# Binarized convolution, patch attention and gated experts over 32 images

A Trainium2 kernel in raw Bass, and a series of changes to it. Each change is traced through the code, then its result is given.

A preamble turns all 32 images through PSUM for statistics and lets the vector engine prepare weights and constants, with small products from the tensor, scalar and gpsimd engines. Then every engine runs the same `walk`: a `PRELUDE` for image 0, a first pass, a loop of two passes per trip, and two closing passes. Each pass follows one `plan` of steps that mixes the previous, current and next image. PSUM serves as two ring slots of two banks each and two `misc` slots in banks 4 and 5, which the tensor engine fills and the vector and scalar engines empty. Semaphores, most of them with a fixed number of increments per image, order all of it, and `slot_free` holds the tensor engine until the reader of a slot's earlier contents is done.

## The inputs

The reference program's inputs, by name, type and shape:

~~~text
x: float32 [32, 56, 56, 32]
L0_conv_gamma: float32 [32]
L0_conv_beta: float32 [32]
L0_conv_W: float32 [3, 3, 32, 32]
L1_attn_mask: bool [4, 1024]
L1_attn_wq_w: float32 [512, 32]
L1_attn_wq_b: float32 [512]
L1_attn_wk_w: float32 [512, 32]
L1_attn_wk_b: float32 [512]
L1_attn_wv_w: float32 [512, 32]
L1_attn_wv_b: float32 [512]
L1_attn_dense_w: float32 [32, 512]
L1_attn_dense_b: float32 [32]
L1_ffn_router_w: float32 [32, 8]
L1_ffn_router_b: float32 [8]
L1_ffn_expert_w: float32 [8, 32, 32]
L1_ffn_expert_b: float32 [8, 32]
~~~

## The kernel

This version passes the check below. Parts that the changes do not touch are left out, as marked.

~~~python
from contextlib import ExitStack
import concourse.bass as bass
import numpy as np
from concourse import mybir
F32 = mybir.dt.float32
F16 = mybir.dt.float16
BF16 = mybir.dt.bfloat16
ALU = mybir.AluOpType
ACT = mybir.ActivationFunctionType
AX_X = mybir.AxisListType.X
B, HW, C = 32, 56, 32
HEADS, EXPERTS = 16, 8
PR = HW // 2
G = 4
TILES = 7
YL = PR // TILES
PT = YL * PR
SLOTS = TILES * G
PATCHES = TILES * PT
TOKENS = HW * HW
DH = HEADS * C
CH = DH // 128
HPC = HEADS // CH
PITCH = PR + 2
HALF = (4, 3)
COL = [(0, 4 * PT), (4 * PT, 7 * PT)]
LN_EPS, GN_EPS, BN_EPS = 1e-5, 1e-5, 1e-3
DEN_EPS = 1e-5
SHIFT = 2.0 ** -22
def consts():
# ... lines 31 to 54 left out
    first = np.tile(np.arange(EXPERTS, 0, -1, dtype=np.float32), (PT, SLOTS))
# ... lines 56 to 61 left out
def _taps():
    for gi in range(G):
        for go in range(G):
            for i in range(2):
                for j in range(2):
                    kh = 2 * i + 1 - gi // 2 - go // 2
                    kw = 2 * j + 1 - gi % 2 - go % 2
                    if 0 <= kh <= 2 and 0 <= kw <= 2:
                        yield kh, kw, gi, i, j, go
class Img:
    def __init__(self, t, c):
        self.t, self.c = t, c
    def at(self, per, off=0):
        return self.c * per + off if self.t is None else self.t * (2 * per) + (self.c * per + off)
    @property
    def par(self):
        return self.c % 2
RING = {"K": 14, "R": 14, "Q": 14, "G": 2, "LG": 1, "F": 7}
MISC = {"XT": 2, "CV": 2, "XC": 2, "ZT": 4, "SU": 2, "T2": 4, "ZU": 4}
def plan(prev, cur, nxt):
    out = []
    def add(kind, d, n=0):
        if {-1: prev, 0: cur, 1: nxt}[d]:
            out.append((kind, d, n))
# ... lines 86 to 142 left out
PRELUDE = [("XT", 0), ("XT", 1), ("CV", 0), ("CV", 1), ("XC", 0), ("XC", 1), ("SM1", 0), ("PN1", 0), ("XH1", 0),
           ("PL1", 0), ("CS", 0), ("ZT", 0), ("ZT", 1), ("ZT", 2), ("ZT", 3)]
def walk(eng, step):
    def run(steps, t, i):
        done = []
        for kind, d, n in steps:
            m = Img(t, i + d)
            step(kind, m, n, done, Img(t, i))
            done.append((kind, m, n))
    run([(k, 1, n) for k, n in PRELUDE], None, -1)
    run(plan(False, True, True), None, 0)
    with eng.Fori(0, (B - 2) // 2) as t:
        run(plan(True, True, True), t, 1)
        run(plan(True, True, True), t, 2)
    run(plan(True, True, False), None, B - 1)
    run(plan(True, False, False), None, B)
def build(nc, x, gamma, beta, conv_taps, conv_rows, wq, wk, wv, wd, wd_b, we, eyec, mean4, pair, dsum, sel,
          p2c, tabdc, tabnc, tabkc, firstc, validc, out):
    ctx = ExitStack()
    with ctx:
        def sb(name, shape, dt=F32):
            return ctx.enter_context(nc.sbuf_tensor(name, shape, dt))
        def sem(name):
            return ctx.enter_context(nc.semaphore(name))
# ... lines 167 to 239 left out
        ps = ctx.enter_context(nc.psum_tensor("ps", [128, 8, 512], F32))
        def ring(s):
            return ps[:, 2 * s:2 * s + 2, :]
        def misc(s):
            return ps[:, 4 + s, :]
# ... lines 245 to 282 left out
        den_made = sem("den_made")
        recip_made = sem("recip_made")
        rhigh_made = sem("rhigh_made")
        r_made = sem("r_made")
        qr_made = sem("qr_made")
        t1b_made = sem("t1b_made")
# ... lines 289 to 291 left out
        gate_made = sem("gate_made")
        prod_made = sem("prod_made")
        pool_add = sem("pool_add")
        ffn_made = sem("ffn_made")
        out_made = sem("out_made")
        def wait(eng, s, v):
            if not isinstance(v, int) or v > 0:
                eng.wait_ge(s, v)
        def ring_no(done, it):
            n = sum(k in RING for k, _, _ in done)
            if it.t is None and it.c <= 0:
                return n % 2, n
            return n % 2, it.at(52, n - 22)
        def misc_no(done, it):
            n = sum(k in MISC for k, _, _ in done)
            if it.t is None and it.c <= 0:
                base = 0 if it.c < 0 else 10
                return n % 2, n + base
            return n % 2, it.at(20, n + (2 if it.t is not None or it.c < B else -8))
        def nd_no(done, it):
            n = sum(k == "NM" or (k == "DN" and j in (3, 6)) for k, _, j in done)
            return n if it.t is None and it.c == 0 else it.at(6, n - 4)
        READ = {"K": (k_made, 14), "R": (qr_made, 14), "Q": (q_made, 14), "G": (g_made, 2), "LG": (route_step, 18),
                "F": (prod_made, 7), "XT": (xres_made, 2), "CV": (t1_made, 2), "XC": (xc_made[0], 2),
                "ZT": (z_made[0], 4), "SU": (den_made, 2), "T2": (t2_made, 4), "ZU": (z_made[1], 4)}
        block = ctx.enter_context(nc.Block())
        @block.sync
        def _(sp):
            sp.dma_start(eye_center[:, :], eyec).then_inc(eye_in, 16)
            for dst, src in ((mean4_sb[:, :], mean4), (views["rows"], conv_rows),
                             (small[:, 0:1], gamma), (small[:, 1:2], beta), (small[:, 2:3], wd_b)):
                sp.dma_start(dst, src).then_inc(consts_in, 16)
            x4 = x.rearrange("(q b) h w c -> q b (h w c)", b=4).rearrange("q b (p f) -> q p b f", p=PT)
            def stage_load(q, k, turned):
                wait(sp, stage_turned, turned)
                sp.dma_start(stage[k], q).then_inc(stage_in[k], 16)
            for k in range(2):
                stage_load(x4[k], k, 0)
            for dst, src in ((pair_sb[:, :], pair), (dsum_sb[:, :], dsum), (views["taps"], conv_taps),
                             (views["valid"], validc), (views["wqa"], wq[0]), (wqb_s, wq[1]), (views["wka"], wk[0]),
                             (wkb_s, wk[1]), (views["wea"], we[0]), (web_s, we[1]), (wva_s, wv[0]), (wvb_s, wv[1]),
                             (wd_s, wd), (p2[:, :, :, :, :].rearrange("p a b c d -> p (a b c d)"), p2c),
                             (tabd[:, :], tabdc), (tabk[:, :, :].rearrange("p a b -> p (a b)"), tabkc),
                             (first[:, :], firstc), (sel_s[0], sel[:, 0:1024]),
                             (qflat[:, at:at + 1024], sel[:, 1024:2048]),
                             (tabn[:, :, :].rearrange("p a b -> p (a b)"), tabnc)):
                sp.dma_start(dst, src).then_inc(consts_in, 16)
            with sp.Fori(1, 4) as t:
                for k in range(2):
                    wait(sp, stage_turned, t * 8 + (4 * k - 4))
                    sp.dma_start(stage[k], x4[bass.ds(t * 2 + k, 1)].rearrange("q p b f -> (q p) b f"))\
                        .then_inc(stage_in[k], 16)
            xt_v = xt[:, :].rearrange("p (j d e) -> p j d e", j=TILES, d=2)
            def rows_of(a, m, yl):
                img = a[m.at(1):m.at(1) + 1] if m.t is None else a[bass.ds(m.at(1), 1)]
                return img.rearrange("b (q j d) (z e) c -> (b q) z (j d) (e c)", j=TILES, d=2, e=2)[yl]
            def load(m):
                for yl in range(YL):
                    sp.dma_start(xt_v[PR * yl:PR * yl + PR].rearrange("p j d e -> p (j d) e"), rows_of(x, m, yl))\
                        .then_inc(x_in, 16)
            def step(kind, m, n, done, it):
                if kind == "XT" and n == 0:
                    wait(sp, xres_made, m.at(2))
                    load(m)
                if kind == "CV" and n == 0:
                    sp.wait_ge(binarized, m.at(2, 2))
                    wait(sp, t1_made, m.at(2))
                    for g in range(G):
                        dy, dx = g // 2, g % 2
                        q = slice(32 * g, 32 * g + 32)
                        src = nat[q, 1 - dy:1 - dy + PR + 1, 1 - dx:1 - dx + PR + 1]
                        sp.dma_start(shifted[q, 0:PR + 1, 0:PR + 1], src).then_inc(shift_in, 16)
                if kind == "OUT":
                    sp.wait_ge(out_made, m.at(1, 1))
                    for yl in range(YL):
                        src = ffn[PR * yl:PR * yl + PR, :, :].rearrange("p (a e) c -> p a (e c)", e=2)
                        sp.dma_start(rows_of(out, m, yl), src).then_inc(out_stored, 16)
            walk(sp, step)
            sp.wait_ge(out_stored, 16 * YL * B)
        @block.tensor
        def _(pe):
            eye = eye_center[:, 0:128]
            pe.wait_ge(eye_in, 16)
            with pe.Fori(0, 4) as t:
                for k in range(2):
                    pe.wait_ge(stage_in[k], t * 16 + 16)
                    for b in range(4):
                        if k == 1:
                            pe.wait_ge(stage_read, t * 8 + (4 * k + b - 3))
                        elif b == 0:
                            pe.wait_ge(stage_read, t * 8)
                        for j in range(TILES):
                            bank = 2 * b + (j >= 4)
                            dst = ps[:, bank, (j % 4) * PT:(j % 4 + 1) * PT]
                            mm = pe.transpose(dst, stage[k][:, b, j * 128:(j + 1) * 128], eye[0:PT, 0:PT])
                        mm.then_inc(stage_turned, 1)
            pe.wait_ge(consts_in, 16 * 25)
            pe.wait_ge(dve_pre, 1)
            pe.matmul(ps[:, 0, 0:B], mean4_sb[:, :], bw[:, 0, :], start=True, stop=True).then_inc(pe_pre, 1)
            pe.wait_ge(dve_pre, 2)
            pe.matmul(ps[:, 1, 0:B], mean4_sb[:, :], bw[:, 2, :], start=True, stop=True).then_inc(pe_pre, 1)
            for h in range(HEADS):
                pe.wait_ge(dve_pre, 3 + h)
                mm = pe.matmul(ps[:, 2, C * h:C * h + C], wvr[:, :] if h % 2 == 0 else xres[0:32, 128:256],
                               wd_s[:, C * h:C * h + C], start=True, stop=True)
                mm.then_inc(pe_pre, 1)
            def slot_free(kinds, done, it):
                past = [(k, m, n) for k, m, n in done if k in kinds]
                if len(past) >= 2:
                    k, m, n = past[-2]
                    s, per = READ[k]
                    pe.wait_ge(s, m.at(per, n + 1))
                elif kinds is RING:
                    wait(pe, q_made, it.at(14))
                    wait(pe, prod_made, it.at(7, -7))
                else:
                    wait(pe, den_made, it.at(2))
                    wait(pe, z_made[0], it.at(4, 4) if it.t is not None or it.c < B else 4 * B)
                    wait(pe, z_made[1], it.at(4, -4))
            def nd_free(done, it):
                wait(pe, nd_read, nd_no(done, it))
            def step(kind, m, n, done, it):
                if kind in RING:
                    slot_free(RING, done, it)
                    o = ring(ring_no(done, it)[0])
                if kind in MISC:
                    slot_free(MISC, done, it)
                    o = misc(misc_no(done, it)[0])
                if kind == "XT":
                    pe.wait_ge(x_in, m.at(64, 64))
                    for k in range(HALF[n]):
                        j = 4 * n + k
                        mm = pe.transpose(o[:, PT * k:PT * k + PT], xt[:, 128 * j:128 * j + 128], eye[0:PT, 0:PT])
                    mm.then_inc(misc_full, 1)
                elif kind == "CV":
                    pe.wait_ge(shift_in, m.at(64, 64))
                    w = HALF[n]
                    dst = o[:, 0:w * PT].rearrange("p (j y x) -> p j y x", j=w, y=YL)
                    for k in range(4):
                        di, dj = k // 2, k % 2
                        src = shifted[:, di:di + PR, dj:dj + PR].rearrange("p (y j) x -> p j y x", j=TILES)
                        mm = pe.matmul(dst, conv_w[:, k, :], src[:, 4 * n:4 * n + w], start=(k == 0), stop=(k == 3))
                    mm.then_inc(misc_full, 1)
                elif kind == "XC":
                    pe.wait_ge(t1_made, m.at(2, n + 1))
                    for k in range(HALF[n]):
                        j = 4 * n + k
                        mm = pe.matmul(o[0:PT, 128 * k:128 * k + 128], t1[:, m.par, PT * j:PT * j + PT],
                                       eye_center[:, 128:256], start=True, stop=True)
                    mm.then_inc(misc_full, 1)
                elif kind in ("ZT", "ZU"):
                    ln = kind == "ZU"
                    pe.wait_ge(parts_made[ln], m.at(1, 1))
                    pe.wait_ge(eye16_made, 1)
                    of = o.bitcast(F16)
                    for k in range(7):
                        for q, w in (((0, 32), (32, 32), (64, 32), (96, 32)) if k == 0 else ((0, 64), (64, 64))):
                            mm = pe.matmul(of[q:q + w, PT * k:PT * k + PT], parts[ln][:, 7 * n + k, q % 64:q % 64 + w],
                                           eye16[0:PT, 0:PT], is_transpose=True, start=True, stop=True)
                    mm.then_inc(misc_full, 1)
                elif kind == "K":
                    pe.wait_ge(z_made[0], m.at(4, (2 * n + 1) // 7 + 1))
                    for k in range(2):
                        s = 2 * n + k
                        mm = pe.matmul(o[0:PT, k, :], z1[:, m.par, PT * s:PT * s + PT], wk16[:, :], start=True, stop=True)
                    mm.then_inc(ring_full, 1)
                elif kind == "KX":
                    pe.wait_ge(k_made, m.at(14, n + 1))
                    if n == 0:
                        pe.wait_ge(xcs_made, m.at(1, 1))
# ... lines 462 to 494 left out
                elif kind == "SU":
                    pe.wait_ge(nd_read, nd_count(done, it))
                    a, b = COL[n]
                    pe.matmul(o[:, 0:b - a], dsum_sb[:, :], dcs[:, a:b], start=True, stop=True).then_inc(misc_full, 1)
                elif kind == "R":
                    j, k0 = n // 2, 2 * (n % 2)
                    pe.wait_ge(r_made, m.at(2, 1 + (j >= 4)))
                    for k in range(2):
                        for g in range(G):
# ... lines 504 to 520 left out
                elif kind == "T2":
# ... lines 522 to 525 left out
                    for jj, j in enumerate(tiles):
                        dst = o[0:PT, 256 * jj:256 * jj + 256]
                        pe.matmul(dst, t1b[:, PT * j:PT * j + PT], eye_center[:, :], start=True, stop=False)
                        for a in range(2):
                            mm = pe.matmul(dst.rearrange("p (q a c) -> p q a c", q=2, a=2)[:, :, a, :],
                                           pbuf[:, j, a, :], pair_sb[:, :].rearrange("p (q c) -> p q c", q=2),
                                           start=False, stop=(a == 1))
                    mm.then_inc(misc_full, 1)
                elif kind == "LG":
                    pe.wait_ge(z_made[1], m.at(4, 4))
# ... lines 536 to 538 left out
                    mm.then_inc(ring_full, 1)
                elif kind == "F":
                    for k in range(4):
                        s = 4 * n + k
                        mm = pe.matmul(o[0:PT, k // 2, 256 * (k % 2):256 * (k % 2) + 256], z2[:, PT * s:PT * s + PT],
                                       we16[:, 0:EXPERTS * C], start=True, stop=True)
                    mm.then_inc(ring_full, 1)
            def nd_count(done, it, t2_round=None):
                if t2_round is None:
                    return nd_no(done, it)
                upto = [d for k, d in enumerate(done) if d[0] != "NM" or d[2] <= t2_round]
                return nd_no(upto, it)
            pe.wait_ge(dve_pre, 22)
            walk(pe, step)
        @block.scalar
        def _(act):
            act.wait_ge(dve_pre, 19)
            for v in range(2):
                for cs in range(2):
                    q = slice(64 * v + 32 * cs, 64 * v + 32 * cs + 32)
                    dst = p2[q, :, cs, :, 0:C]
                    last = act.activation(dst, ps[q, 2, :].rearrange("p (a h o) -> p a h o", a=CH, h=HPC), ACT.Copy,
                                          scale=SHIFT)
            last.then_inc(act_pre, 1)
            act.wait_ge(dve_pre, 22)
            def step(kind, m, n, done, it):
                if kind in RING:
                    s, no = ring_no(done, it)
                    o = ring(s)
                if kind in MISC:
                    s, no = misc_no(done, it)
                    o = misc(s)
                if kind == "XT":
                    act.wait_ge(binarized, m.at(2, n + 1))
                    if n == 0:
                        wait(act, t1_made, m.at(2))
                    a, b = COL[n]
                    act.activation(xres[:, a:b], o[:, 0:b - a], ACT.Identity, bias=conv_bias).then_inc(xres_made, 1)
                elif kind == "XC":
                    act.wait_ge(misc_full, no + 1)
                    if n == 0:
                        wait(act, parts_made[0], m.at(1))
                        wait(act, ssum_made[0], m.at(1))
                    a, w = 16 * n, 4 * HALF[n]
                    src = o[0:PT, 0:w * C].rearrange("p (s c) -> p s c", c=C)
                    act.activation(xc[0][:, a:a + w, :], src, ACT.Copy)
                    act.activation(sq[0][:, a:a + w, :], src, ACT.Square).then_inc(xc_made[0], 1)
                elif kind in ("XH1", "XH2"):
                    ln = kind == "XH2"
                    act.wait_ge(xn_made[ln], m.at(1, 1))
                    act.activation(parts[ln][:, :, 0:C], xn[ln][:, :, :], ACT.Copy).then_inc(high_made[ln], 1)
                elif kind in ("ZT", "ZU"):
                    ln = kind == "ZU"
                    act.wait_ge(misc_full, no + 1)
                    if ln and n == 0:
                        wait(act, prod_made, m.at(7))
                    dst = (z2 if ln else z1[:, m.par, :])[:, 7 * PT * n:7 * PT * (n + 1)]
                    act.activation(dst, o.bitcast(F16)[:, 0:7 * PT], ACT.Copy).then_inc(z_made[ln], 1)
                elif kind == "K":
                    act.wait_ge(ring_full, no + 1)
                    if n < 2:
                        wait(act, q_made, m.at(14))
                    else:
                        act.wait_ge(k_made, m.at(14, n - 1))
                    act.activation(ebuf[0:PT, n % 2, :].rearrange("p (a b) -> p a b", a=2), o[0:PT, :, :], ACT.Exp,
                                   bias=minus_one[0:PT, :]).then_inc(kexp_made, 1)
                elif kind == "Q":
                    act.wait_ge(ring_full, no + 1)
                    act.wait_ge(k_made, m.at(14, 14)) if n < 2 else act.wait_ge(q_made, m.at(14, n - 1))
                    act.activation(ebuf[:, n % 2, 0:2 * G * PT].rearrange("p (a b) -> p a b", a=2), o[:, :, 0:G * PT],
                                   ACT.Exp, bias=minus_one).then_inc(qexp_made, 1)
                elif kind == "KT":
                    act.wait_ge(ktx_done, m.at(14, 14))
                    act.activation(ktsb[:, :], kt_bank, ACT.Copy).then_inc(kt_copied, 1)
                elif kind == "G":
                    act.wait_ge(ring_full, no + 1)
                    src = o[:, :, 0:2 * HPC * 33].rearrange("p k (a h o) -> p k a h o", a=2, h=HPC)
                    dflat = dmat[:, :, :, :].rearrange("p c a h -> p (c a h)")
                    for h in range(HPC):
                        q = slice(32 * h, 32 * h + 32)
                        act.activation(gmat[q, 2 * n:2 * n + 2, :, :], src[q, :, :, h, 0:C], ACT.Copy)
                        for k in range(2):
                            c = 2 * n + k
                            last = act.activation(dmat[q, c, :, HPC * c + h], src[q, k, :, h, C], ACT.Copy)
                    last.then_inc(g_made, 1)
                elif kind == "SU":
                    act.wait_ge(misc_full, no + 1)
                    wait(act, r_made, m.at(2, n)) if n == 0 else None
                    a, b = COL[n]
                    act.activation(den[:, a:b], o[:, 0:b - a], ACT.Identity, bias=den_eps).then_inc(den_made, 1)
                elif kind == "T2":
                    act.wait_ge(misc_full, no + 1)
                    if n == 0:
                        wait(act, out_made, m.at(1))
                        wait(act, parts_made[1], m.at(1))
                        wait(act, ssum_made[1], m.at(1))
                    w = min(2, TILES - 2 * n)
                    src = o[0:PT, 0:256 * w].rearrange("p (j q f) -> p j q f", j=w, q=2)
                    cen = src[:, :, 1, :].rearrange("p j (g c) -> p j g c", g=G)
                    a = 2 * n
                    act.activation(t2[:, 128 * a:128 * (a + w)].rearrange("p (j f) -> p j f", j=w), src[:, :, 0, :],
                                   ACT.Copy)
                    sl = slice(G * a, G * (a + w))
                    act.activation(xc[1][:, sl, :].rearrange("p (j g) c -> p j g c", j=w), cen, ACT.Copy)
                    act.activation(sq[1][:, sl, :].rearrange("p (j g) c -> p j g c", j=w), cen, ACT.Square)\
                        .then_inc(t2_made, 1)
                elif kind == "TB":
                    act.wait_ge(t1_made, m.at(2, 2))
                    act.activation(t1b[:, :], t1[:, m.par, :], ACT.Identity, bias=dense_b).then_inc(t1b_made, 1)
                elif kind == "LG":
                    act.wait_ge(route_step, m.at(18, 13))
                    act.activation(rmax[:, 3, :], rmax[:, 2, :], ACT.Exp).then_inc(ratio_made, 1)
            walk(act, step)
        @block.gpsimd
        def _(pool):
            nc.gpsimd.memset(power[:, :], -0.5).then_inc(pool_pre, 1)
            pool.wait_ge(pool_pre, 1)
            pool.wait_ge(dve_pre, 20)
            nc.gpsimd.tensor_tensor(bw[:, 4, :], bw[:, 3, :], power[:, :], ALU.pow).then_inc(pool_pre, 1)
            pool.wait_ge(dve_pre, 21)
            nc.gpsimd.tensor_tensor(bn_inv, bn_half, power[:, 0:1], ALU.pow).then_inc(pool_pre, 1)
            def step(kind, m, n, done, it):
                if kind in ("PN1", "PN2"):
                    ln = kind == "PN2"
                    pool.wait_ge(var_made[ln], m.at(1, 1))
                    nc.gpsimd.tensor_tensor(rstd[ln][:, :], varr[ln][:, :], power[0:PT, 0:SLOTS], ALU.pow)\
                        .then_inc(rstd_made[ln], 1)
                    pool.wait_ge(rstd_made[ln], m.at(1, 1))
                    wait(pool, high_made[ln], m.at(1))
                    nc.gpsimd.tensor_tensor(xn[ln][:, :, 0:C - 1], xc[ln][:, :, 0:C - 1],
                                            rstd[ln][:, :].unsqueeze(2).to_broadcast([PT, SLOTS, C - 1]), ALU.mult)\
                        .then_inc(xn_made[ln], 1)
                elif kind in ("PL1", "PL2"):
                    ln = kind == "PL2"
                    pool.wait_ge(high_made[ln], m.at(1, 1))
                    nc.gpsimd.tensor_tensor(parts[ln][:, :, C:2 * C], xn[ln][:, :, :], parts[ln][:, :, 0:C],
                                            ALU.subtract).then_inc(parts_made[ln], 1)
                elif kind == "CS":
                    pool.wait_ge(xn_made[0], m.at(1, 1))
                    wait(pool, ktx_done, m.at(14))
                    for k in range(2):
                        last = nc.gpsimd.tensor_tensor(xcs[:, :, k, :], xn[0][:, :, :],
                                                       tabk[:, k, :].unsqueeze(2).to_broadcast([PT, SLOTS, C]), ALU.mult)
                    last.then_inc(xcs_made, 1)
                elif kind == "F":
                    pool.wait_ge(prod_made, m.at(7, n + 1))
                    if n == 0:
                        wait(pool, out_stored, m.at(64))
                    p = prod[:, n % 2, :, :]
                    nc.gpsimd.tensor_tensor(half1[:, :, :], p[:, :, 0:4 * C], p[:, :, 4 * C:], ALU.add)\
                        .then_inc(pool_add, 1)
                    pool.wait_ge(pool_add, m.at(14, 2 * n + 1))
                    nc.gpsimd.tensor_tensor(half2[:, :, :], half1[:, :, 0:2 * C], half1[:, :, 2 * C:], ALU.add)\
                        .then_inc(pool_add, 1)
                    pool.wait_ge(pool_add, m.at(14, 2 * n + 2))
                    nc.gpsimd.tensor_tensor(ffn[:, 4 * n:4 * n + 4, :], half2[:, :, 0:C], half2[:, :, C:], ALU.add)\
                        .then_inc(ffn_made, 1)
            walk(pool, step)
        @block.vector
        def _(dve):
            own = [0]
            chain = sem("chain")
            def link(ins):
                own[0] += 1
                ins.then_inc(chain, 1)
                dve.wait_ge(chain, own[0])
# ... lines 705 to 711 left out
            with dve.Fori(0, 4) as t:
                for k in range(2):
                    for b in range(4):
                        img = t * 8 + (4 * k + b)
                        dve.wait_ge(stage_turned, img + 1)
                        for h in range(2):
                            last = v.bn_stats(stats[:, bass.ds(img, 1), 6 * h:6 * h + 6].rearrange("p a k -> p (a k)"),
                                              ps[:, 2 * b + h, 0:HALF[h] * PT])
                        last.then_inc(stage_read, 1)
            dve.wait_ge(stage_read, B)
            dve.wait_ge(consts_in, 16 * 25)
            for b in range(B):
                last = v.bn_aggr(mv[:, b, :], stats[:, b, :])
            link(last)
            v.tensor_copy(bw[:, 0, :], mv[:, :, 0]).then_inc(dve_pre, 1)
            dve.wait_ge(pe_pre, 1)
            link(v.tensor_copy(bw[:, 1, :], ps[:, 0, 0:B]))
            link(v.tensor_tensor(bw[:, 5, :], mv[:, :, 0], bw[:, 1, :], ALU.subtract))
            link(v.tensor_tensor(bw[:, 6, :], bw[:, 5, :], bw[:, 5, :], ALU.mult))
            v.tensor_tensor(bw[:, 2, :], mv[:, :, 1], bw[:, 6, :], ALU.add).then_inc(dve_pre, 1)
            link(v.tensor_tensor(wva_s, wva_s, wvb_s, ALU.subtract))
            for h in range(HEADS):
# ... lines 734 to 736 left out
                v.tensor_copy(xres[0:32, o:o + 128].rearrange("p (k a) -> p k a", k=4),
                              wva_s[:, C * h:C * h + C].unsqueeze(1).to_broadcast([32, 4, C])).then_inc(dve_pre, 1)
            dve.wait_ge(pe_pre, 2 + HEADS)
            v.tensor_scalar(minus_one, minus_one, 1.0, None, ALU.mult).then_inc(dve_pre, 1)
            link(v.tensor_scalar(bw[:, 3, :], ps[:, 1, 0:B], GN_EPS, None, ALU.add))
            link(v.tensor_copy(bw[:, 7, :], ps[:, 1, 0:B]))
            v.tensor_copy(small[:, 12:13], small[:, 0:1]).then_inc(dve_pre, 1)
            dve.wait_ge(pool_pre, 2)
            link(v.tensor_tensor(bw[:, 5, :], bw[:, 7, :], bw[:, 4, :], ALU.mult))
            link(v.tensor_tensor(bw[:, 6, :], bw[:, 5, :], bw[:, 4, :], ALU.mult))
            link(v.tensor_reduce(bn_gain, bw[:, 6, :], AX_X, ALU.add))
            v.tensor_scalar(bn_half, bn_gain, 1.0 / B, BN_EPS, ALU.mult, ALU.add).then_inc(dve_pre, 1)
            dve.wait_ge(pool_pre, 3)
            link(v.tensor_tensor(bn_gain, bn_inv, gamma_c, ALU.mult))
# ... lines 751 to 767 left out
            for dst, a, b, w in ((wq16, views["wqa"], wqb_s, DH), (wk16, views["wka"], wkb_s, DH),
# ... lines 769 to 771 left out
                link(v.tensor_tensor(dst[64:128, 0:w], a[64:128], dst[64:128, 0:w], ALU.subtract))
            v.tensor_copy(eye16[:, :], eye_center[:, 0:128]).then_inc(eye16_made, 1)
            link(v.tensor_copy(sel16[:, 0:1024], sel_s[0]))
            link(v.tensor_copy(sel16[:, 1024:2048], qflat[:, at:at + 1024]))
            dve.wait_ge(act_pre, 1)
            v.tensor_copy(small[:, 12:13], small[:, 0:1]).then_inc(dve_pre, 1)
            def step(kind, m, n, done, it):
                if kind in RING:
# ... lines 780 to 784 left out
                if kind == "XT":
                    dve.wait_ge(misc_full, no + 1)
                    if n == 0:
                        wait(dve, shift_in, m.at(64))
# ... lines 789 to 791 left out
                    for y in range(YL):
                        last = v.tensor_scalar(dst[:, :, y, :],
                                               o[:, 0:w * PT].rearrange("p (j y x) -> p j y x", j=w, y=YL)[:, :, y, :],
                                               bin_a[:, i], bin_thr[:, i], ALU.mult, ALU.is_ge)
                    last.then_inc(binarized, 1)
                elif kind == "CV":
                    dve.wait_ge(misc_full, no + 1)
                    dve.wait_ge(xres_made, m.at(2, n + 1))
                    if n == 0:
                        wait(dve, t1b_made, m.at(1, -1))
                    a, b = COL[n]
                    v.scalar_tensor_tensor(t1[:, m.par, a:b], o[:, 0:b - a], conv_scale2, xres[:, a:b], ALU.mult,
                                           ALU.add).then_inc(t1_made, 1)
                elif kind in ("SM1", "SM2"):
                    ln = kind == "SM2"
                    if ln:
                        dve.wait_ge(t2_made, m.at(4, 4))
                    else:
                        dve.wait_ge(xc_made[0], m.at(2, 2))
                    v.tensor_reduce(ssum[ln][:, :], sq[ln][:, :, :], AX_X, ALU.add).then_inc(ssum_made[ln], 1)
                    dve.wait_ge(ssum_made[ln], m.at(1, 1))
# ... lines 813 to 825 left out
                                           ebuf[:, n % 2, 0:2 * G * PT].rearrange("p (a b) -> p a b", a=2), ALU.max,
                                           ALU.min).then_inc(q_made, 1)
                elif kind == "DN" and n in (3, 6):
                    h = n // 4
                    a, b = COL[h]
                    dve.wait_ge(nd_full, nd_no(done, it) + 1)
                    wait(dve, den_made, m.at(2))
                    v.tensor_tensor(dcs[:, a:b], nd_bank[:, 0:b - a], tabd[:, a:b], ALU.mult).then_inc(nd_read, 1)
                elif kind == "RC":
                    a, b = COL[n]
                    dve.wait_ge(den_made, m.at(2, n + 1))
                    v.reciprocal(den[:, a:b], den[:, a:b]).then_inc(recip_made, 1)
                    dve.wait_ge(recip_made, m.at(2, n + 1))
                    v.tensor_copy(rs[:, a:b], den[:, a:b]).then_inc(rhigh_made, 1)
                    dve.wait_ge(rhigh_made, m.at(2, n + 1))
                    v.tensor_tensor(rs[64:128, a:b], den[64:128, a:b], rs[64:128, a:b], ALU.subtract)\
                        .then_inc(r_made, 1)
                elif kind == "R":
                    j, k0 = n // 2, 2 * (n % 2)
                    dve.wait_ge(ring_full, no + 1)
                    v.tensor_tensor(qbuf[:, k0:k0 + 2, j, :], o[:, :, 0:G * PT], qbuf[:, k0:k0 + 2, j, :], ALU.mult)\
                        .then_inc(qr_made, 1)
                elif kind == "NM":
                    w = min(2, TILES - 2 * n)
                    dve.wait_ge(nd_full, nd_no(done, it) + 1)
                    if n == 0:
                        wait(dve, t2_made, m.at(4))
                    v.tensor_tensor(pbuf[:, 2 * n:2 * n + w, :, :].rearrange("p j a t -> p (j a t)"),
                                    nd_bank[:, 0:2 * PT * w],
                                    tabn[:, 2 * n:2 * n + w, :].rearrange("p j t -> p (j t)"), ALU.mult)\
                        .then_inc(nd_read, 1)
                elif kind == "LG":
                    dve.wait_ge(ring_full, no + 1)
                    shape = [PT, SLOTS, EXPERTS]
                    def grid(a):
                        return a.rearrange("p (s e) -> p s e", e=EXPERTS)
                    def spread(a):
                        return a.unsqueeze(2).to_broadcast(shape)
                    logits, hot1, hot2, rest = (route[:, k, :] for k in range(4))
                    top1, top2, diff, ratio, w1, w2 = (rmax[:, k, :] for k in range(6))
                    k = [0]
                    def tick(ins):
                        k[0] += 1
                        ins.then_inc(route_step, 1)
                        dve.wait_ge(route_step, m.at(18, k[0]))
# ... lines 871 to 888 left out
                elif kind == "F":
                    dve.wait_ge(ring_full, no + 1)
                    if n == 0:
                        dve.wait_ge(gate_made, m.at(1, 1))
                    wait(dve, ffn_made, m.at(7, max(n - 1, 0)))
                    w = 4 * EXPERTS
                    v.tensor_tensor(prod[:, n % 2, :, :].rearrange("p s (e c) -> p (s e) c", c=C),
                                    o[0:PT, :, :].rearrange("p k (s c) -> p (k s) c", c=C),
                                    gate[:, w * n:w * n + w].unsqueeze(2).to_broadcast([PT, w, C]), ALU.mult)\
                        .then_inc(prod_made, 1)
                elif kind == "OUT":
                    dve.wait_ge(ffn_made, m.at(7, 7))
# ... lines 901 to 903 left out
def kernel(**inputs):
# ... lines 905 to 910 left out
    def column(a):
        return _np.ascontiguousarray(_np.tile(a, G)[:, None])
    def folded(w, b, const, copies):
        n = w.shape[1]
        a = _np.concatenate([w[0:C - 1], b[None, :]], 0)
        r = _np.concatenate([_np.tile(w[C - 1:C], (C - 1, 1)), _np.full((1, n), const, f)], 0)
        return _np.stack([_np.tile(a, (copies, 1)), _np.tile(r, (copies, 1))])
# ... lines 918 to 921 left out
    rows = _np.tile(conv.reshape(9 * C, C).T, (G, 1))
# ... lines 923 to 938 left out
    args = {k: nc.dram_tensor(f"in_{k}", a.shape, _mybir.dt.from_np(a.dtype), kind="ExternalInput").ap()
            for k, a in arrays.items()}
    out = nc.dram_tensor("out_0", (B, HW, HW, C), F32, kind="ExternalOutput").ap()
# ... lines 942 to 945 left out
~~~

## The check

Each version is built for the chip and then run in the instruction-level simulator with its race detector on. The run must end, and the outputs must be finite and agree with the reference within bounds. A version can fail by a data race (a PSUM bank conflict among them), a semaphore race, a deadlock, NaN or inf, wrong values, a read of memory that it has not written, or a refusal by the build. The simulator fills memory that was never written with NaN and refuses most reads of bytes that still belong to an earlier tile.

## Change 1, to the kernel above

~~~diff
--- before.py
+++ after.py
@@ -445,8 +445,8 @@
                     pe.wait_ge(eye16_made, 1)
                     of = o.bitcast(F16)
                     for k in range(7):
-                        for q, w in (((0, 32), (32, 32), (64, 32), (96, 32)) if k == 0 else ((0, 64), (64, 64))):
-                            mm = pe.matmul(of[q:q + w, PT * k:PT * k + PT], parts[ln][:, 7 * n + k, q % 64:q % 64 + w],
+                        for q in (0, 64):
+                            mm = pe.matmul(of[q:q + 64, PT * k:PT * k + PT], parts[ln][:, 7 * n + k, :],
                                            eye16[0:PT, 0:PT], is_transpose=True, start=True, stop=True)
                     mm.then_inc(misc_full, 1)
                 elif kind == "K":
@@ -548,7 +548,6 @@
                     return nd_no(done, it)
                 upto = [d for k, d in enumerate(done) if d[0] != "NM" or d[2] <= t2_round]
                 return nd_no(upto, it)
-            pe.wait_ge(dve_pre, 22)
             walk(pe, step)
         @block.scalar
         def _(act):
~~~

The change issues each `ZT` and `ZU` transpose as two 64-partition matmuls for every `k`, and removes the tensor engine's wait for `dve_pre` 22 before `walk`. Two things are to be checked: whether the two matmuls fill all 128 partitions of `of` with the same values as before, and whether the remaining waits order every tensor-engine step after the preamble's accesses to `ps` and its weight writes.

Each slot of `parts` has 64 columns: `XH1` and `XH2` write `0:C`, the gpsimd subtraction writes `C:2 * C`, and `C` is 32. The old `k == 0` case sent columns 0-31 and 32-63 to partitions 0 and 32, and again to 64 and 96. The matmuls at `q` = 0 and 64 put all 64 columns on partitions 0-63 and 64-127. The placement is the same, and all 128 partitions are filled.

Before `walk` the tensor engine has passed `pe.wait_ge(dve_pre, 1)`, which follows `dve.wait_ge(stage_read, B)`, so the `bn_stats` reads of all eight banks are done. `PRELUDE` opens with two `XT` steps. They read `xt`, behind `x_in` 64, and `eye`, behind `eye_in`, and write banks 4 and 5; the later preamble products lie in banks 0, 1 and 2.

The third step, `CV` 0, finds `XT` 0 in `slot_free` and waits for `xres_made` 1. The scalar engine raises it only after its own `act.wait_ge(dve_pre, 22)`, so this step and all tensor steps queued behind it follow the weight writes.

Verdict: it passes the check.

Result: the version passed the check.

## Change 2, to the kernel above

~~~diff
--- before.py
+++ after.py
@@ -560,7 +560,6 @@
                     last = act.activation(dst, ps[q, 2, :].rearrange("p (a h o) -> p a h o", a=CH, h=HPC), ACT.Copy,
                                           scale=SHIFT)
             last.then_inc(act_pre, 1)
-            act.wait_ge(dve_pre, 22)
             def step(kind, m, n, done, it):
                 if kind in RING:
                     s, no = ring_no(done, it)
~~~

The change removes the scalar engine's wait for `dve_pre` 22 between its preamble activations and its `walk`. Two things are to be checked: whether the `binarized` wait in `XT` orders the first write of `xres` after the preamble's last use of that buffer, and whether every constant that the scalar steps read, such as `conv_bias` and `den_eps`, is complete before its first read.

`dve_pre` counts 2 for `bw`, 16 for the heads, and reaches 19 at `minus_one`. That increment stands behind `dve.wait_ge(pe_pre, 2 + HEADS)`, and `pe_pre` 18 belongs to the last head matmul. So the reads of `xres[0:32, 128:256]` are done when `act.wait_ge(dve_pre, 19)`, which stays, passes. The first scalar step, `XT` 0 of image 0, also waits for `binarized` 1, raised by the vector engine's `XT` step, which is queued behind its entire preamble. The write of `xres` therefore follows the buffer's last preamble use.

The same wait carries the constants. Before its own `walk` the vector engine waits for `consts_in` 16 * 25, `pool_pre` 3, `pe_pre` 18 and `act_pre` 1, and it issues the 22nd `dve_pre` increment ahead of any step. The Trainium skill's PSUM page calls the ScalarE and VectorE queues strict FIFO. Hence `binarized` 1 comes after every vector preamble write, `conv_bias` and `den_eps` included, and the scalar steps `K`, `SU` and `TB` are queued behind the `XT` 0 that waits for it.

Verdict: it passes the check.

Result: the version passed the check.

## Change 3, on top of change 1

~~~diff
--- before.py
+++ after.py
@@ -312,7 +312,7 @@
             n = sum(k == "NM" or (k == "DN" and j in (3, 6)) for k, _, j in done)
             return n if it.t is None and it.c == 0 else it.at(6, n - 4)
         READ = {"K": (k_made, 14), "R": (qr_made, 14), "Q": (q_made, 14), "G": (g_made, 2), "LG": (route_step, 18),
-                "F": (prod_made, 7), "XT": (xres_made, 2), "CV": (t1_made, 2), "XC": (xc_made[0], 2),
+                "F": (prod_made, 7), "XT": (binarized, 2), "CV": (t1_made, 2), "XC": (xc_made[0], 2),
                 "ZT": (z_made[0], 4), "SU": (den_made, 2), "T2": (t2_made, 4), "ZU": (z_made[1], 4)}
         block = ctx.enter_context(nc.Block())
         @block.sync
@@ -442,7 +442,7 @@
                 elif kind in ("ZT", "ZU"):
                     ln = kind == "ZU"
                     pe.wait_ge(parts_made[ln], m.at(1, 1))
-                    pe.wait_ge(eye16_made, 1)
+                    pe.nop(); pe.wait_ge(eye16_made, 1)
                     of = o.bitcast(F16)
                     for k in range(7):
                         for q in (0, 64):
@@ -548,6 +548,7 @@
                     return nd_no(done, it)
                 upto = [d for k, d in enumerate(done) if d[0] != "NM" or d[2] <= t2_round]
                 return nd_no(upto, it)
+            pe.wait_ge(dve_pre, 22)
             walk(pe, step)
         @block.scalar
         def _(act):
@@ -568,7 +569,7 @@
                     s, no = misc_no(done, it)
                     o = misc(s)
                 if kind == "XT":
-                    act.wait_ge(binarized, m.at(2, n + 1))
+                    act.wait_ge(misc_full, no + 1)
                     if n == 0:
                         wait(act, t1_made, m.at(2))
                     a, b = COL[n]
~~~

The change names `binarized` as the `XT` release in `READ`, makes the scalar `XT` step wait on `misc_full`, restores the tensor engine's `dve_pre` wait and adds a `nop`. Two things are to be checked: whether the scalar read into `xres` finishes before the tensor engine rewrites that `misc` slot, and whether `misc_full` at `no + 1` marks the `XT` transposes complete.

`READ["XT"]` now names `binarized`. `CV` 0 takes bank 4 again, and `slot_free` holds it for `binarized` 1, which the vector engine raises after its own read. Its `shift_in` wait follows `binarized` 2. The scalar read reports through `xres_made`, which is in neither wait, so `CV` 0 can overwrite bank 4 while that read runs. This is a fault, but the bank is contested earlier.

`misc_full` rises once per `XT`, on the last of its transposes, and matmuls complete in program order, so `no + 1` = 1 does mark image 0's first half complete. The vector `XT` step waits on the same line, `dve.wait_ge(misc_full, no + 1)`. One count thus releases both engines: the vector `tensor_scalar` reads and the scalar activation into `xres` all read `misc(0)`, bank 4, on all 128 partitions, and the scalar engine no longer waits for `binarized`.

The Trainium skill's PSUM page says that two engines in one bank and quadrant collide, two reads included. This happens in the very first `XT`, before `CV` 0 writes, and either read can return wrong data.

Verdict: it fails with a data race.

Result: the version failed with a data race.

~~~text
PsumBankConflict: PSUM bank conflict (core 0): Activation READ(ps) and the earlier DVE READ(ps) both use PSUM bank 4, partitions 0-31, and nothing orders them: the earlier instruction is DVE instruction #166 and engine Activation is only synchronized with DVE instructions through #162. Two engines may not access one 2048-byte PSUM bank within the same 32-partition quadrant at the same time, reads included and whether or not their bytes overlap (here partitions 0-127 on DVE and 0-127 on Activation): the bank is one single-ported RAM per partition and the hardware does not arbitrate. On trn2 the NEFF runs to completion and NRT reports TRAINIUM_NC_ERROR_TYPE_PSUM_COLLISION (NRT_EXEC_COMPLETED_WITH_ERR, code 1004), a colliding read can return corrupted data and a colliding Activation or DVE write is mostly dropped; measured for every pairing of a PE write, an Activation read or write and a DVE read or write in one block, clean across quadrants and across banks. Order the two with a semaphore wait, or put them on different banks. (neuron-cc's scheduler fences such pairs, in a pass concourse does not run; Tile serializes the accesses to each PSUM bank.)
[cut]
~~~

## Change 4, to the kernel above

~~~diff
--- before.py
+++ after.py
@@ -372,19 +372,19 @@
         def _(pe):
             eye = eye_center[:, 0:128]
             pe.wait_ge(eye_in, 16)
-            with pe.Fori(0, 4) as t:
+            def turn(t):
                 for k in range(2):
                     pe.wait_ge(stage_in[k], t * 16 + 16)
                     for b in range(4):
-                        if k == 1:
-                            pe.wait_ge(stage_read, t * 8 + (4 * k + b - 3))
-                        elif b == 0:
-                            pe.wait_ge(stage_read, t * 8)
+                        wait(pe, stage_read, t * 8 + (4 * k + b - 3))
                         for j in range(TILES):
                             bank = 2 * b + (j >= 4)
                             dst = ps[:, bank, (j % 4) * PT:(j % 4 + 1) * PT]
                             mm = pe.transpose(dst, stage[k][:, b, j * 128:(j + 1) * 128], eye[0:PT, 0:PT])
                         mm.then_inc(stage_turned, 1)
+            turn(0)
+            with pe.Fori(1, 4) as t:
+                turn(t)
             pe.wait_ge(consts_in, 16 * 25)
             pe.wait_ge(dve_pre, 1)
             pe.matmul(ps[:, 0, 0:B], mean4_sb[:, :], bw[:, 0, :], start=True, stop=True).then_inc(pe_pre, 1)
~~~

The change moves the tensor engine's first staging pass out of the loop as `turn(0)` and gives every image its own `stage_read` wait. Two things are to be checked: whether `t * 8 + (4 * k + b - 3)` counts the `bn_stats` reads of the image that last held the same banks, and whether `turn(0)` may skip the waits whose value is not positive.

Image `t * 8 + (4 * k + b)`, called `img` on the vector side, goes to banks `2 * b` and `2 * b + 1`, so it reuses the banks of image `img - 4`. The vector engine raises `stage_read` once per image, on the second of its two `bn_stats`, in image order. A count of `img - 3` therefore says that images 0 to `img - 4` have been read. The new wait is exactly that number: 5 for image 8, which replaces image 4, and 28 for image 31. Each awaited read concerns an image already turned and announced by `stage_turned`, so no wait needs a later transpose.

In `turn(0)`, `t` is the integer 0. For `k` = 0 the values are -3, -2, -1 and 0, and the helper `wait` emits nothing. Images 0 to 3 are the first users of the eight banks, so no reader has to be awaited. For `k` = 1 the values are 1 to 4, the reads of images 0 to 3. `stage_in[k]` is awaited at 16 there, and at 32, 48 and 64 in the loop, one load for each `k` and `t`.

Verdict: it passes the check.

Result: the version passed the check.
